# A change to a kernel

A Trainium2 kernel in raw Bass. Each change is traced through the code before it is run; then its result is given, and at the end why.

## The inputs

The reference program's inputs, by name, type and shape:

~~~text
L0_attn_x: float32 [1, 4096, 256]
L0_attn_Wq: float32 [256, 256]
L0_attn_bq: float32 [256]
L0_attn_Wk: float32 [256, 256]
L0_attn_bk: float32 [256]
L0_attn_Wv: float32 [256, 256]
L0_attn_bv: float32 [256]
L0_attn_Wo: float32 [256, 256]
L0_attn_bo: float32 [256]
L0_ffn_wqkv: float32 [2, 256, 1536]
L0_ffn_q_scale: float32 [2, 64]
L0_ffn_k_scale: float32 [2, 64]
L0_ffn_wo: float32 [2, 512, 256]
L0_ffn_ln_g: float32 [2, 256]
L0_ffn_ln_b: float32 [2, 256]
L0_ffn_w1: float32 [2, 256, 1364]
L0_ffn_b1: float32 [2, 1364]
L0_ffn_w2: float32 [2, 682, 256]
L0_ffn_b2: float32 [2, 256]
~~~

## The kernel

This version passes the check below. Parts that the changes do not touch are left out, as marked.

~~~python
import math
from contextlib import ExitStack, contextmanager
# ... lines 3 to 8 stand in the diff
ACT = mybir.ActivationFunctionType
AX = mybir.AxisListType
P = 128
S = 4096
E = 256
NT = S // P
C = 512
NC = S // C
TPC = C // P
EC = E // P
EPS = 1e-5
MASKED = -1e30
H, D = 16, 16
GH = 4
G = H // GH
DV = D + 1
NPART = 2
KQ = 3 * D
KM = KQ + NPART
ROWS = 64
VW = 32
VALL = (H - 1) * DV + VW
NPRE = 4
LH, LD = 8, 64
INNER = LH * LD
DEPTH = 2
HID = E * 4 * 2 // 3
HC = (HID + P - 1) // P
HP = HC * P
def repeat(eng, n, body):
    body(0)
    with eng.Fori(1, n) as c:
        body(c)
def upto(eng, s, n):
    if not isinstance(n, int) or n > 0:
        eng.wait_ge(s, n)
@contextmanager
def semaphores(nc, prefix=""):
    taken = []
    def sem(name):
        taken.append(nc.alloc_semaphore(prefix + name))
        return taken[-1]
# ... lines 51 to 57 left out
def project(nc, X, kst, qst, vall, consts, x, w_qkv, b_cols, b_v, cos, sin, ident, identb, mask_k, mask_q, k_parts, q_parts):
    with ExitStack() as ctx:
        def sb(name, shape, dt=F32):
            return ctx.enter_context(nc.sbuf_tensor(name, shape, dt))
        sem = ctx.enter_context(semaphores(nc, "p_"))
        id_sb, id_b, mk_sb, mq_sb = consts
# ... lines 64 to 81 left out
        parts = sb("pparts", [P, 2, 2 * NPART, C], F32R)
# ... lines 83 to 98 left out
        def _(sp):
# ... lines 100 to 105 left out
            def preload(c):
                for u in range(2):
                    sp.wait_ge(parts_out[u], 16 * 4 * (c + 1))
                load_k_block(sp, kst[0], k_parts, 0, c, pre_in)
                load_q_block(sp, qst[c], q_parts, 0, c, pre_in)
# ... lines 111 to 119 left out
            for dst, src in ((id_b, identb), (mk_sb, mask_k), (mq_sb, mask_q)):
# ... lines 121 to 124 left out
            for r in range(2):
                sp.dma_start(kst[0][ROWS * r + KQ:ROWS * r + KM, :, :].rearrange("a p (b n) -> a (p b) n", n=P).bitcast(F32),
# ... lines 127 to 151 left out
        def _(pool):
            def inverse(c):
                cols = slice(c * TPC, (c + 1) * TPC)
                pool.wait_ge(aggr_done, (c + 1) * TPC)
                pool.tensor_scalar(ve[:, cols], mv[:, cols, 1], EPS, None, ALU.add).then_inc(ve_done, 1)
# ... lines 157 to 163 left out
            pool.memset(kst[0][:, 0, :].bitcast(F32), 0.0).then_inc(kst_null, 1)
            inverse(0)
            pool.memset(kst[0][:, 1, :].bitcast(F32), 0.0).then_inc(kst_null, 1)
            inverse(1)
            for i in range(NPRE):
                pool.memset(qst[i][:, :, :].bitcast(F32), 0.0).then_inc(qst_null, 1)
            for c in range(NC):
                if c + 2 < NC:
                    inverse(c + 2)
                for u in range(2):
                    k = 2 * c + u
                    for s in range(2):
# ... lines 176 to 182 left out
                        pool.tensor_tensor(rot[:, u, s, :], t[:, u, 2 * s, :], t[:, u, 2 * s + 1, :],
                                           (ALU.subtract, ALU.add)[s]).then_inc(rot_done, 1)
                    for s in range(2 - u):
                        pool.wait_ge(rot_done, 2 * k + s + 1)
                        pool.wait_ge(hi_done, 2 * k + s + 1)
                        pool.tensor_tensor(parts[:, u, 2 + s, :], rot[:, u, s, :], parts[:, u, s, :].bitcast(F32), ALU.subtract
                                           ).then_inc(lo_pool, 1)
        @block.scalar
        def _(act):
# ... lines 192 to 234 left out
        def _(pe):
            def turn(c):
# ... lines 237 to 244 left out
            turn(0)
            pe.wait_ge(wh_done, 1)
            pe.wait_ge(wl_done, 1)
            for c in range(NC):
                b = c % 2
                for u in range(2):
# ... lines 251 to 260 left out
                    if u == 0 and c + 1 < NC:
                        turn(c + 1)
# ... lines 263 to 276 left out
        def _(dve):
# ... lines 278 to 292 left out
            def low(c):
                for e in range(EC):
                    dve.wait_ge(xh_done, c * EC + e + 1)
                    dve.tensor_tensor(xl[:, c % 2, e, :], ps_t[:, e, :], xh[:, c % 2, e, :].bitcast(F32), ALU.subtract
                                      ).then_inc(xl_done, 1)
            def rope(c, u):
                b = c % 2
                k = 2 * c + u
                for s in range(2):
                    dve.wait_ge(p_done, 2 * k + s + 1)
                    if u == 0 and s == 0:
                        dve.wait_ge(cs_in[b], 32 * (c // 2 + 1))
                    if c > 0:
                        dve.wait_ge(rot_done, 2 * (k - 2) + 2)
                    for i in range(2):
                        dve.scalar_tensor_tensor(out=t[:, u, s + 2 * i, :], in0=ps_p[u][:, s, :],
                                                 scalar=bc_sb[:, 2 * u + s:2 * u + s + 1], in1=cs[:, b, i ^ s, :],
                                                 op0=ALU.add, op1=ALU.mult).then_inc(rope_done, 1)
            def low_last(c):
                dve.wait_ge(rot_done, 4 * c + 4)
                dve.wait_ge(hi_done, 4 * c + 4)
                dve.tensor_tensor(parts[:, 1, 3, :], rot[:, 1, 1, :], parts[:, 1, 1, :].bitcast(F32), ALU.subtract
                                  ).then_inc(lo_dve, 1)
            measure(0)
            center(0)
            dve.wait_ge(wh_done, 1)
            dve.tensor_tensor(w_l[:, :, :], w_f[:, :, :], w_h[:, :, :].bitcast(F32), ALU.subtract).then_inc(wl_done, 1)
            measure(1)
            low(0)
            dve.wait_ge(bvh_done, 1)
            dve.tensor_tensor(bv_l[:, :], bv_sb[:, :], bv_h[:, :].bitcast(F32), ALU.subtract).then_inc(bvl_done, 1)
            dve.wait_ge(id_in, 32)
            dve.wait_ge(bvl_done, 1)
            dve.tensor_scalar(bv_l[:, :], bv_l[:, :], id_sb[:, 1:2], None, ALU.mult).then_inc(bvs_done, 1)
            dve.wait_ge(bvs_done, 1)
            dve.scalar_tensor_tensor(out=bv_m[:, :], in0=bv_h[:, :].bitcast(F32), scalar=id_sb[:, 0:1], in1=bv_l[:, :],
                                     op0=ALU.mult, op1=ALU.add).then_inc(bvm_done, 1)
            center(1)
            measure(2)
            for c in range(NC):
                rope(c, 0)
                if c > 0:
                    low_last(c - 1)
                if c + 1 < NC:
                    low(c + 1)
                if c + 2 < NC:
                    center(c + 2)
                rope(c, 1)
                if c + 3 < NC:
# ... lines 342 to 348 stand in the diff
    total = marks[-1]
    need = [0.0] * total
    for t in range(total):
        need[t] = float(max([marks[b] for b in range(len(order)) if starts[b] - AHEAD <= t]))
    for t in range(total - 2, -1, -1):
        need[t] = max(need[t], need[t + 1] - (1.25 if t < sum(sizes[:NC]) else 1.0))
# ... lines 355 to 374 stand in the diff
                turned += 1
            todo = []
        plan.append((b, todo))
    return first, plan
def load_k_block(eng, kst, k_parts, g, j, done):
    cols = slice(j * C, (j + 1) * C)
    kh = k_parts[g * GH:(g + 1) * GH, :, :, cols].rearrange("(p x) t d n -> x (t d) p n", x=2)
    for x in range(2):
        eng.dma_start(kst[ROWS * x:ROWS * x + 2 * D, :, cols].bitcast(F32), kh[x]).then_inc(done, 16)
        eng.dma_start(kst[ROWS * x + 2 * D:ROWS * x + KQ, :, cols].bitcast(F32), kh[x, 0:D]).then_inc(done, 16)
def load_q_block(eng, qst, q_parts, g, j, done):
    qh = q_parts[g * GH:(g + 1) * GH, :, :, j * C:(j + 1) * C].rearrange("(p x) t d n -> x (t d) p n", x=2)
    for x in range(2):
        eng.dma_start(qst[ROWS * x:ROWS * x + D, :, :].bitcast(F32), qh[x, 0:D]).then_inc(done, 16)
        eng.dma_start(qst[ROWS * x + D:ROWS * x + KQ, :, :].bitcast(F32), qh[x]).then_inc(done, 16)
def global_attention(nc, kst, qst, vall, consts, k_parts, q_parts, o_raw):
    with ExitStack() as ctx:
        def sb(name, shape, dt=F32):
            return ctx.enter_context(nc.sbuf_tensor(name, shape, dt))
        sem = ctx.enter_context(semaphores(nc))
        PAIRS = GH // 2
        QR, MR, SR, PR = 8, 2, 3, 3
        id_f, id_b, mk_sb, mq_sb = consts
        kst = kst + [sb("kst1", [P, PAIRS, S], F32R)]
        qst = qst + [sb(f"qst{i}", [P, PAIRS, C], F32R) for i in range(NPRE, QR)]
        one = sb("gone", [P, P])
        probs = sb("probs", [P, PR, GH, C])
# ... lines 402 to 409 stand in the diff
        ps_o = ctx.enter_context(nc.psum_tensor("ps_o", [P, C], F32))
        one_set, q_null, k_null, one_in = sem("g_one_set"), sem("g_q_null"), sem("g_k_null"), sem("g_one_in")
        zero_set = sem("g_zero_set")
        k_in = [[sem(f"g_k_in{h}_{j}") for j in range(NC)] for h in range(2)]
        q_in = [sem(f"g_q_in{i}") for i in range(QR)]
        m_in = [sem(f"g_m_in{i}") for i in range(QR)]
        max_scored = sem("g_max_scored")
        max_read = sem("g_max_read")
        negm_done = sem("g_negm_done")
        m1_done = sem("g_m1_done")
        split_done = sem("g_split_done")
        turned = sem("g_turned")
        mrow_done = sem("g_mrow_done")
        scored = sem("g_scored")
        exp_done = sem("g_exp_done")
        pv_done = sem("g_pv_done")
# ... lines 426 to 431 stand in the diff
        steps = [(b, g, j, i) for b, (g, j) in enumerate(order) for i in range(TPC * (j + 1))]
        NSTEP = len(steps)
        last_step = {st[0]: s for s, st in enumerate(steps)}
        stream = first + [u for _, todo in plan for u in todo]
# ... lines 436 to 441 stand in the diff
        def q_slot(b):
            return b % QR
        def q_use(b):
            return b // QR + 1
        def q_loads(b):
            return q_use(b) - (q_slot(b) < NPRE)
        def k_loads(g, j):
            return g // 2 + 1 - (g % 2 == 0 and j < NPRE)
        block = ctx.enter_context(nc.Block())
        def load_k(eng, g, j):
            load_k_block(eng, kst[g % 2], k_parts, g, j, k_in[g % 2][j])
        @block.sync
        def _(sp):
            def load_q(b):
                g, j = order[b]
                load_q_block(sp, qst[q_slot(b)], q_parts, g, j, q_in[q_slot(b)])
            for b in range(NPRE, QR):
# ... lines 459 to 483 stand in the diff
        def _(pool):
            pool.memset(zero[:, :], 0.0).then_inc(zero_set, 1)
            for i in range(NPRE, QR):
# ... lines 487 to 503 stand in the diff
                act.wait_ge(pv_done, 2 * last_step[b] + 2)
                if b >= 2:
                    act.wait_ge(o_out[b % 2], 16 * (b // 2))
                act.activation(o_sb[:, b % 2, :], ps_o[:, :], ACT.Copy).then_inc(o_done, 1)
            queue = []
            for s, (b, g, j, i) in enumerate(steps):
                off = max(0, i - TPC * j) * P
                if s >= PR:
                    act.wait_ge(pv_done, 2 * (s - PR) + 2)
                for h in range(GH):
                    n = GH * s + h
                    act.wait_ge(scored, n + 1)
                    act.activation(probs[:, s % PR, h, off:C], sslots[n % SR][:, off:C], ACT.Exp, scale=float(D) ** -0.5
                                   ).then_inc(exp_done, 1)
                if i == 0 and b > 0:
                    take_sums(b - 1)
                    if b % NC == 0 and b // NC + 1 < G:
                        queue = [(b // NC + 1, jj) for jj in range(NC)]
                elif queue:
                    load_k(act, *queue.pop(0))
            take_sums(NB - 1)
        @block.vector
        def _(dve):
            dve.memset(ps_o[:, :], 0.0).then_inc(o_zero, 1)
            for unit in stream:
                b = unit[1]
                g, j = order[b]
                slot = mslots[place[unit] % MR]
                if unit[0] == "max":
                    _, _, a, hp, cc = unit
                    n = max_at[unit]
                    width = P * (a + 1) if cc == j else C
                    dve.wait_ge(max_scored, n + 1)
                    h = a * GH + 2 * hp
                    dve.tensor_reduce(mp[b % 2][:, h:h + 2, cc:cc + 1], slot[:, :, 0:width], AX.X, ALU.max).then_inc(max_read, 1)
                    if n + 1 == max_last[b]:
                        dve.wait_ge(max_read, n + 1)
                        if b >= 2:
                            dve.wait_ge(split_done, b - 1)
                        dve.tensor_reduce(negm[:, b % 2, :], mp[b % 2][:, :, 0:j + 1], AX.X, ALU.max, negate=True
                                          ).then_inc(negm_done, 1)
                else:
# ... lines 546 to 552 stand in the diff
            seen_k = set()
            seen_q = set()
            def need_k(g, j):
                for jj in range(j + 1):
                    if (g, jj) not in seen_k:
                        seen_k.add((g, jj))
                        if g == 1 and jj == 0:
                            pe.wait_ge(one_in, 32)
                        if k_loads(g, jj):
                            pe.wait_ge(k_in[g % 2][jj], 16 * 4 * k_loads(g, jj))
            def do(unit):
                b = unit[1]
                g, j = order[b]
                n = place[unit]
                slot = mslots[n % MR]
                if n >= MR:
                    old = stream[n - MR]
                    if old[0] == "max":
                        pe.wait_ge(max_read, max_at[old] + 1)
                    else:
                        pe.wait_ge(mrow_done, old[1] + 1)
                if unit[0] == "max":
                    _, _, a, hp, cc = unit
                    if b not in seen_q:
                        seen_q.add(b)
                        if q_loads(b):
                            pe.wait_ge(q_in[q_slot(b)], 16 * 4 * q_loads(b))
                    need_k(g, cc)
                    width = P * (a + 1) if cc == j else C
                    for x in range(2):
                        rows = slice(ROWS * x, ROWS * x + ROWS)
                        last = pe.matmul(slot[:, x, 0:width], qst[q_slot(b)][rows, hp, a * P:(a + 1) * P],
                                         kst[g % 2][rows, hp, cc * C:cc * C + width], start=True, stop=True)
                    if cc == j:
                        for x in range(2):
                            last = pe.matmul(slot[:, x, a * P:width], id_b[:, :], mq_sb[:, :], start=False, stop=True,
                                             skip_group_check=True)
# ... lines 590 to 621 stand in the diff
                if half == 0:
# ... lines 623 to 628 stand in the diff
                    last = pe.matmul(ps_o[32 * h:32 * h + VW, lo:hi], vall[:, i, (g * GH + h) * DV:(g * GH + h) * DV + VW],
                                     probs[:, s % PR, h, lo:hi], start=(i == 0 and half == 0), stop=(s == last_step[b]),
                                     tile_position=(0, 32 * h), skip_group_check=True)
                last.then_inc(pv_done, 1)
            for unit in first:
                do(unit)
            score(0, 0)
# ... lines 636 to 649 stand in the diff
        def sb(name, shape, dt=F32):
            return ctx.enter_context(nc.sbuf_tensor(name, shape, dt))
        sem = ctx.enter_context(semaphores(nc))
        HH = H // 2
        wo_sb = sb("owo", [P, 2, E])
        bo_sb = sb("obo", [P, E])
        id_sb = sb("oid", [P, P])
        sel = sb("osel", [P, P, D])
        den = sb("oden", [P, C])
        rec = sb("orec", [P, C])
        raw = sb("oraw", [P, 2, S])
        on = sb("oon", [P, 2, 2, C])
        Y = sb("oy", [P, NT, E])
        ps_d = [ctx.enter_context(nc.psum_tensor(f"ops_d{i}", [P, C], F32)) for i in range(4)]
        ps_y = [ctx.enter_context(nc.psum_tensor(f"ops_y{i}", [P, 2, E], F32)) for i in range(4)]
        id_in, const_in, den_in = sem("o_id_in"), sem("o_const_in"), sem("o_den_in")
        raw_in = [sem(f"o_raw_in{c}") for c in range(NC)]
        sel_done = sem("o_sel_done")
        rec_done = sem("o_rec_done")
        bc_done = sem("o_bc_done")
        on_done = sem("o_on_done")
        y_done = sem("o_y_done")
        y_out = sem("o_y_out")
        y_stored = sem("o_y_stored")
        block = ctx.enter_context(nc.Block())
        @block.sync
        def _(sp):
            sp.dma_start(id_sb[:, :], ident).then_inc(id_in, 16)
            for c in range(NC):
                sp.dma_start(den[H * c:H * c + H, :], o_raw[:, c, D::32, :]).then_inc(den_in, 16)
            sp.dma_start(wo_sb[:, :, :], w_o).then_inc(const_in, 16)
            sp.dma_start(bo_sb[:, :], b_o).then_inc(const_in, 16)
            for c in range(NC):
                for g in range(G):
                    at = (g % 2) * GH * D
                    sp.dma_start(raw[at:at + GH * D, g // 2, c * C:(c + 1) * C],
                                 o_raw[g, c, :, :].rearrange("(h d) n -> h d n", d=32)[:, 0:D, :]).then_inc(raw_in[c], 16)
            for c in range(NC):
                sp.wait_ge(y_out, 2 * c + 2)
                sp.dma_start(y_rows[:, c * TPC:(c + 1) * TPC, :], Y[:, c * TPC:(c + 1) * TPC, :]).then_inc(y_stored, 16)
            sp.wait_ge(y_stored, 16 * NC)
        @block.scalar
        def _(act):
# ... lines 693 to 696 left out
        def _(pe):
# ... lines 698 to 723 left out
        def _(dve):
# ... lines 725 to 727 left out
            def weigh(c):
                dve.wait_ge(raw_in[c], 16 * G)
                for e in range(2):
                    n = 2 * c + e
                    dve.wait_ge(bc_done, n + 1)
                    if c >= 2:
                        dve.wait_ge(y_done, 2 * (c - 1))
                    dve.tensor_tensor(on[:, c % 2, e, :], raw[:, e, c * C:(c + 1) * C], ps_d[n % 4][:, :], ALU.mult).then_inc(on_done, 1)
            weigh(0)
            for c in range(NC):
                if c + 1 < NC:
                    weigh(c + 1)
                for b in range(2):
                    n = 2 * c + b
                    dve.wait_ge(y_done, n + 1)
                    dve.tensor_tensor(Y[:, TPC * c + 2 * b:TPC * c + 2 * b + 2, :], ps_y[n % 4][:, :, :],
                                      bo_sb[:, :].rearrange("p (o e) -> p o e", o=1).broadcast_to([P, 2, E]), ALU.add).then_inc(y_out, 1)
def local_attention_layer(nc, layer, X, w_qkv, w_o, rope, scale_cols, ident, identb, window_mask):
    with ExitStack() as ctx:
        def sb(name, shape, dt=F32):
            return ctx.enter_context(nc.sbuf_tensor(f"a{layer}_{name}", shape, dt))
        sem = ctx.enter_context(semaphores(nc, f"a{layer}_"))
        def psum(name, shape):
            return ctx.enter_context(nc.psum_tensor(f"a{layer}_{name}", shape, F32))
# ... lines 752 to 754 left out
        RW, PR, VR = 6, 4, 10
# ... lines 756 to 780 left out
        negm = sb("negm", [P, 2, RW * P], F32R)
        PT = sb("PT", [P, PR, 4, 2 * N2])
# ... lines 783 to 794 left out
        (xt_done, hh_done, hl_done, p_done, sq_done, rope_done, rot_done, ss_done, sse_done, sst_done, ssc_done, rn_done, rnx_done,
         bc_done, nrm_done, v_done, vc_done, s1_done, max_done, mh_done, ml_done, mt_done, nm_done, s2_done, exp_done,
# ... lines 797 to 812 left out
        def _(sp):
# ... lines 814 to 824 left out
        def _(pool):
# ... lines 826 to 829 left out
            def low_part(p, q):
                if live(p):
# ... lines 832 to 834 left out
                    pool.tensor_tensor(oT_lo[:, 2 * q:2 * q + 2, :].rearrange("p a b -> p (a b)"),
                                       on[:, 2 * q:2 * q + 2, :].rearrange("p a b -> p (a b)"),
                                       oT_hi[:, 2 * q:2 * q + 2, :].rearrange("p a b -> p (a b)").bitcast(F32), ALU.subtract
                                       ).then_inc(olo_done, 1)
            for k in range(NI + 4):
                low_part(k - 4, 1)
                if live(k):
                    for g in range(4):
# ... lines 843 to 846 left out
                        pool.tensor_tensor(rot[:, g, :, :].rearrange("p a b -> p (a b)"),
                                           t[:, n % 2, 0, :, :].rearrange("p a b -> p (a b)"),
                                           t[:, n % 2, 1, :, :].rearrange("p a b -> p (a b)"), ALU.add).then_inc(rot_done, 1)
# ... lines 850 to 856 left out
        def _(act):
# ... lines 858 to 863 left out
            def weights(kb):
                for b in range(2):
                    act.wait_ge(s2_done, kb + 1)
                    if b == 0 and kb >= PR:
                        act.wait_ge(av_done, 2 * (last_pair(kb - PR) + 1))
                    w = N2 if kb + 1 < NT else P
                    act.activation(PT[:, kb % PR, 2 * b:2 * b + 2, :].rearrange("p i (q c) -> p i q c", q=2)[:, :, :, 0:w],
                                   SU[:, 2 * b:2 * b + 2, :].rearrange("p i (q c) -> p i q c", q=2)[:, :, :, 0:w],
                                   ACT.Exp).then_inc(exp_done, 1)
            def turn_max(w):
# ... lines 874 to 876 left out
                act.activation(negm[:, :, (w % RW) * P:(w % RW + 1) * P], B7[:, 0:N2].rearrange("p (q c) -> p q c", q=2), ACT.Copy
# ... lines 878 to 937 left out
        def _(pe):
# ... lines 939 to 942 left out
            def mask_unit():
                for i in range(4):
                    pe.matmul(SU[:, i, :], idb_sb[:, :], mask[:, :], start=True, stop=False, skip_group_check=True)
            def score_max(w):
                if w >= 1:
                    pe.wait_ge(max_done, 2 * w)
                if w >= 3:
                    pe.wait_ge(exp_done, 2 * (w - 2))
                mask_unit()
                a = (w % RW) * P
                for q in range(2):
                    pe.wait_ge(nrm_done, 2 * (w // 2) + q + 1)
                    for d in range(2):
                        for at, off, n in (spans(w - 1, 2) if w else [(0, P, P)]):
                            for i in range(4):
                                rows = slice(32 * i, 32 * i + 32)
                                last = pe.matmul(SU[:, i, q * N2 + off:q * N2 + off + n], QK[rows, 4 * q + d, a:a + P],
                                                 QK[rows, 4 * q + 2 + d, at:at + n], start=False, stop=(d == 1),
                                                 tile_position=(32 * i, 0), skip_group_check=True)
                last.then_inc(s1_done, 1)
            def score_turned(kb):
                pe.wait_ge(max_done, 2 * min(kb + 3, NT))
                if kb >= 1:
                    pe.wait_ge(exp_done, 2 * kb)
# ... lines 967 to 970 left out
                for q in range(2):
                    for at, off, n in runs:
                        for i in range(4):
                            rows = slice(32 * i, 32 * i + 32)
                            pe.matmul(SU[:, i, q * N2 + off:q * N2 + off + n], row1[rows, :], negm[rows, q, at:at + n],
                                      start=False, stop=False, tile_position=(32 * i, 0), skip_group_check=True)
                for q in range(2):
                    for d in range(2):
                        for at, off, n in runs:
                            for i in range(4):
                                rows = slice(32 * i, 32 * i + 32)
                                last = pe.matmul(SU[:, i, q * N2 + off:q * N2 + off + n], QK[rows, 4 * q + 2 + d, a:a + P],
                                                 QK[rows, 4 * q + d, at:at + n], start=False, stop=(d == 1),
                                                 tile_position=(32 * i, 0), skip_group_check=True)
# ... lines 985 to 1013 left out
            def values(n):
# ... lines 1015 to 1019 left out
                else:
# ... lines 1021 to 1024 left out
                    elif k >= 1:
# ... lines 1026 to 1031 left out
            def weigh(p, q):
                k = p + 3
                pe.wait_ge(rope_done, 4 * (4 * min(k, NI - 1) + 2 + q + 1))
                if k >= NI:
                    pe.wait_ge(nrm_done, 2 * NI)
                if p >= 1:
                    pe.wait_ge(on_done, 2 * (p - 1) + q + 1)
                if q == 0:
                    pe.wait_ge(exp_done, 2 * (2 * p + 2))
                    pe.wait_ge(vc_done, 2 * p + 2)
                    pe.wait_ge(nm_done, min(2 * k - 1, NT))
                else:
                    pe.wait_ge(ssc_done, min(k + 1, NI))
                    if p >= 1:
                        pe.wait_ge(x2_done, p)
                sums = (B7, B6)[q]
                parts = [(kb, pc, oc, n) for kb, pc, oc, n in ((2 * p - 1, P, 0, P), (2 * p, 0, 0, N2), (2 * p + 1, 0, P, P))
                         if kb >= 0]
                for d in range(3):
                    for j, (kb, pc, oc, n) in enumerate(parts):
                        for i in range(4):
                            h = 4 * q + i
                            out = BP[q][32 * i:32 * i + 32, d, oc:oc + n] if d < 2 else sums[32 * i:32 * i + 32, oc:oc + n]
                            v = V[:, kb % VR, h * LD + HQ * d:h * LD + HQ * d + HQ] if d < 2 else ones[:, :]
                            last = pe.matmul(out, v, PT[:, kb % PR, i, q * N2 + pc:q * N2 + pc + n],
                                             start=(d != 1 and j == 0), stop=(j == len(parts) - 1),
                                             tile_position=(0, 32 * i), skip_group_check=True)
                last.then_inc(av_done, 1)
            for k in range(NI + 4):
# ... lines 1061 to 1072 left out
                if live(k - 4):
                    weigh(k - 4, 1)
# ... lines 1075 to 1115 left out
                if live(k):
                    pe.wait_ge(sq_done, 4 * k + 4)
                    pe.wait_ge(vc_done, 2 * k + 2)
                    for d in range(2):
                        for g in range(4):
                            last = pe.matmul(B6[32 * g:32 * g + 32, 0:N2], blocks[:, :], sq[:, g, d, :], start=(d == 0),
                                             stop=(d == 1), tile_position=(0, 32 * g), skip_group_check=True)
# ... lines 1123 to 1130 left out
                if live(k - 3):
                    weigh(k - 3, 0)
        @block.vector
        def _(dve):
# ... lines 1135 to 1141 left out
            dve.tensor_tensor(wq_lo[:, :, :].rearrange("p a b -> p (a b)"), stage[:, 0:EC * 3 * INNER],
                              wq_hi[:, :, :].rearrange("p a b -> p (a b)").bitcast(F32), ALU.subtract).then_inc(wl_done, 1)
# ... lines 1144 to 1146 left out
            dve.tensor_tensor(wo_lo[:, :, :].rearrange("p a b -> p (a b)"), stage[:, 0:OC * E],
                              wo_hi[:, :, :].rearrange("p a b -> p (a b)").bitcast(F32), ALU.subtract).then_inc(wl_done, 1)
            dve.wait_ge(nsc_done, 1)
            dve.wait_ge(set_done, 10)
            def row_max(w):
# ... lines 1152 to 1166 left out
                dve.scalar_tensor_tensor(out=lo, in0=mx[:, w % 2, :, :], scalar=-1.0, in1=hi.bitcast(F32),
                                         op0=ALU.mult, op1=ALU.subtract).then_inc(ml_done, 1)
            def turn(k, g):
# ... lines 1170 to 1194 left out
            for k in range(NI + 4):
                if win(2 * k - 3):
                    row_max(2 * k - 3)
                if live(k):
# ... lines 1199 to 1206 left out
                    dve.tensor_tensor(hT_lo[:, k % 2, :, 1:N2 + 1], B7[:, :].rearrange("p (e n) -> p e n", e=EC),
                                      hT_hi[:, k % 2, :, 1:N2 + 1].bitcast(F32), ALU.subtract).then_inc(hl_done, 1)
# ... lines 1209 to 1221 left out
                if live(k - 4):
# ... lines 1223 to 1225 left out
                    dve.tensor_tensor(xt, B6[:, :], xt, ALU.add).then_inc(x2_done, 1)
                if live(k):
                    turn(k, 0)
                    turn(k, 1)
                if win(2 * k - 2):
                    row_max(2 * k - 2)
                if live(k):
                    turn(k, 2)
                    turn(k, 3)
# ... lines 1235 to 1240 left out
def mlp_layer(nc, layer, X, w_1, w_2, b_1, ln_cols, b_2, ident, shift, carry):
    with ExitStack() as ctx:
        def sb(name, shape, dt=F32):
            return ctx.enter_context(nc.sbuf_tensor(f"m{layer}_{name}", shape, dt))
        sem = ctx.enter_context(semaphores(nc, f"m{layer}_"))
        def psum(name, shape):
            return ctx.enter_context(nc.psum_tensor(f"m{layer}_{name}", shape, F32))
# ... lines 1248 to 1279 left out
        def slots(eng, slot):
            slot(0)
            with eng.Fori(1, NC) as k:
                slot(k)
            slot(NC)
# ... lines 1285 to 1290 left out
        def _(sp):
# ... lines 1292 to 1298 left out
        def _(pool):
            pool.memset(half[:, :], -0.5).then_inc(half_set, 1)
            pool.wait_ge(half_set, 1)
            def slot(k):
# ... lines 1303 to 1306 left out
                if live(k - 1):
                    c = k - 1
                    for m in range(HC):
# ... lines 1310 to 1312 left out
                        pool.tensor_tensor(u_lo[:, m, :], uf[:, m % 2, :], u_hi[:, m, :].bitcast(F32), ALU.subtract
                                           ).then_inc(ul_done, 1)
            slots(pool, slot)
        @block.scalar
        def _(act):
# ... lines 1318 to 1322 left out
            def slot(k):
# ... lines 1324 to 1339 left out
            slots(act, slot)
        @block.tensor
        def _(pe):
# ... lines 1343 to 1345 left out
            def slot(k):
                if live(k):
                    upto(pe, hn_done, 2 * TPC * k)
                    for a in range(TPC):
                        first = isinstance(k, int) and k == 0 and a == 0
                        last = pe.matmul(bank_sh[:, a, :], sh_sb[:, :], tile(k, a)[:, :, P:E], start=True, stop=first)
                        if not first:
# ... lines 1353 to 1355 left out
                if live(c):
                    pe.wait_ge(hlo_done, c * EC + EC)
                    pe.wait_ge(hhi_done, c * EC + EC)
                    for m in range(HC):
                        for side in range(2):
# ... lines 1361 to 1364 left out
                            elif n == 0:
# ... lines 1366 to 1390 left out
            slots(pe, slot)
        @block.vector
        def _(dve):
            for i, (hi, lo, s, n) in enumerate(((w1_hi, w1_lo, w1_in, EC * 2 * HP), (w2_hi, w2_lo, w2_in, HC * E))):
                dve.wait_ge(wh_done, i + 1)
                dve.tensor_tensor(lo[:, :, :].rearrange("p a b -> p (a b)"), stage[:, 0:n],
                                  hi[:, :, :].rearrange("p a b -> p (a b)").bitcast(F32), ALU.subtract).then_inc(wl_done, 1)
            dve.wait_ge(const_in, 6 * 16)
            def slot(k):
                c = k - 1
                if live(k):
# ... lines 1402 to 1411 left out
                    dve.tensor_scalar(ve[:, :], mv[:, :, 1], EPS, None, ALU.add).then_inc(ve_done, 1)
                    dve.wait_ge(rs_done, k + 1)
                    upto(dve, th_done, k * EC)
                    for a in range(TPC):
                        dve.tensor_scalar(hn[:, a, 0:P], tile(k, a)[:, :, 0:P].rearrange("p a e -> p (a e)"), mv[:, a, 0:1],
                                          rstd[:, a:a + 1], ALU.subtract, ALU.mult).then_inc(hn_done, 1)
                        dve.tensor_scalar(hn[:, a, P:E], bank_sh[:, a, :], mv[:, a, 0:1],
                                          rstd[:, a:a + 1], ALU.subtract, ALU.mult).then_inc(hn_done, 1)
                if live(c):
                    upto(dve, x3_done, c * TPC)
                    for a in range(TPC):
                        dve.tensor_tensor(xb[:, a, :], tile(c, a).rearrange("p a e -> p (a e)"), b2_sb[:, :], ALU.add
                                          ).then_inc(xb_done, 1)
                    for m in range(HC):
# ... lines 1426 to 1432 left out
                        dve.scalar_tensor_tensor(out=uf[:, m % 2, :], in0=bank_u[(2 * m + 1) % UR][:, :],
                                                 scalar=b1_sb[:, m:m + 1], in1=gl[:, m % 2, :], op0=ALU.add, op1=ALU.mult
# ... lines 1435 to 1439 left out
                if live(k):
# ... lines 1441 to 1445 left out
                    for e in range(EC):
                        dve.wait_ge(hhi_done, k * EC + e + 1)
                        dve.tensor_tensor(h_lo[:, e, :], hf[:, e, :], h_hi[:, e, :].bitcast(F32), ALU.subtract
                                          ).then_inc(hlo_done, 1)
                if live(c):
# ... lines 1451 to 1453 left out
                    for a in range(TPC):
                        dve.tensor_tensor(tile(c, a).rearrange("p a e -> p (a e)"), bank_y[:, a, :], xb[:, a, :], ALU.add
                                          ).then_inc(x3_done, 1)
            slots(dve, slot)
def gate(nc, X, y_rows, x, out):
    with ExitStack() as ctx:
# ... lines 1460 to 1463 left out
        sem = ctx.enter_context(semaphores(nc))
# ... lines 1465 to 1470 left out
        def rows(d, c):
            return d[c * C:(c + 1) * C, :].rearrange("(a p) e -> p a e", p=P)
        @block.sync
        def _(sp):
            for c in range(NC):
                sp.dma_start(part(Y, c), part(y_rows, c)).then_inc(y_in[c], 16)
                sp.dma_start(part(x0, c), rows(x, c)).then_inc(x_in[c], 16)
            for c in range(NC):
                sp.wait_ge(sum_done, c + 1)
                sp.dma_start(rows(out, c), part(pr, c)).then_inc(stored, 16)
            sp.wait_ge(stored, 16 * NC)
        @block.scalar
        def _(act):
# ... lines 1484 to 1486 left out
        def _(dve):
            for c in range(NC):
# ... lines 1489 to 1493 left out
                dve.tensor_tensor(part(pr, c), part(sg, c), part(x0, c), ALU.add).then_inc(sum_done, 1)
def build(nc, t, out, stop=99):
    X = nc.alloc_sbuf_tensor("X", [P, NT, E], F32)
    y_rows = nc.dram_tensor("y_rows", [P, NT, E], F32).ap()
    k_parts = nc.dram_tensor("k_parts", [H, NPART, D, S], F32).ap()
    q_parts = nc.dram_tensor("q_parts", [H, NPART, D, S], F32).ap()
    o_raw = nc.dram_tensor("o_raw", [G, NC, P, C], F32).ap()
    with ExitStack() as ctx:
        def sb(name, shape, dt=F32):
            return ctx.enter_context(nc.sbuf_tensor(name, shape, dt))
        kst = [sb("kst0", [P, GH // 2, S], F32R)]
        qst = [sb(f"qst{i}", [P, GH // 2, C], F32R) for i in range(NPRE)]
        vall = sb("vall", [P, NT, VALL])
        consts = (sb("id_f", [P, P]), sb("id_b", [P, P], BF16), sb("mk_sb", [P, P], BF16), sb("mq_sb", [P, P], BF16))
        project(nc, X, kst, qst, vall, consts, t["x"], t["w_qkv"], t["b_cols"], t["b_v"], t["cos"], t["sin"], t["ident"],
                *(t[n].bitcast(BF16) for n in ("identb", "mask_k", "mask_q")), k_parts, q_parts)
        global_attention(nc, kst, qst, vall, consts, k_parts, q_parts, o_raw)
# ... lines 1511 to 1518 left out
def lay_out(inp):
# ... lines 1520 to 1524 left out
    def rows(w):
# ... lines 1526 to 1530 left out
    arr["w_qkv"] = rows(np.concatenate([wq[halves].T, wk[halves].T, wv.T], axis=1))
# ... lines 1532 to 1542 left out
    arr["w_o"] = rows(f["L0_attn_Wo"].T)
    arr["b_o"] = np.ascontiguousarray(np.broadcast_to(f["L0_attn_bo"], (P, E)))
    for l in range(DEPTH):
# ... lines 1546 to 1548 left out
        arr["w_lqkv" + n] = rows(np.concatenate([wqkv[:, by_half], wqkv[:, INNER + by_half], wqkv[:, 2 * INNER:]], axis=1)
                                 ).reshape(P, -1)
        arr["w_lo" + n] = rows(f["L0_ffn_wo"][l][by_half]).reshape(P, -1)
# ... lines 1552 to 1556 left out
        arr["w_1" + n] = rows(w1p.reshape(E, 2 * HP)).reshape(P, -1)
# ... lines 1558 to 1560 left out
        arr["w_2" + n] = rows(w2p).reshape(P, -1)
# ... lines 1562 to 1567 left out
    base = (hd.astype(np.float64) + 0.4 * LD) / (1.4 * LD)
    grow = base[None, :] ** ((np.arange(S)[:, None] - S // 2) / (P / 2.0))
# ... lines 1570 to 1577 left out
def kernel(**inputs):
# ... lines 1579 to 1582 left out
    t = {n: nc.dram_tensor("in_" + n, a.shape, mybir.dt.from_np(a.dtype), kind="ExternalInput").ap()
         for n, a in arrays.items()}
    out = nc.dram_tensor("out", (S, E), F32, kind="ExternalOutput").ap()
# ... lines 1586 to 1588 left out
~~~

## The check

Each version is built for the chip and then run in the instruction-level simulator with its race detector on. The run must end, and the outputs must be finite and agree with the reference within bounds. A version can fail by a data race, a semaphore race, a deadlock, NaN or inf, wrong values, a read of memory that it has not written, or a refusal by the build. The simulator fills memory that was never written with NaN and refuses most reads of bytes that still belong to an earlier tile.

## Change 1, to the kernel above

~~~diff
--- before.py
+++ after.py
@@ -3,6 +3,7 @@
 import concourse.bass as bass
 from concourse import mybir
 F32 = mybir.dt.float32
+I32 = mybir.dt.int32
 BF16 = mybir.dt.bfloat16
 F32R = mybir.dt.float32r
 ALU = mybir.AluOpType
@@ -342,7 +343,7 @@
                     measure(c + 3)
             low_last(NC - 1)
 def pace(order):
-    AHEAD = 6
+    AHEAD = 9
     sizes = [TPC * (j + 1) * (GH // 2) for g, j in order]
     marks = [sum(sizes[:b + 1]) for b in range(len(order))]
     starts = [m - n for m, n in zip(marks, sizes)]
@@ -355,20 +356,26 @@
     units = []
     for b, (g, j) in enumerate(order):
         units += [("max", b, a, hp, cc) for a in range(TPC) for hp in range(GH // 2) for cc in range(j + 1)]
+    LATE = 3
     sent, turned = 0, 0
+    full_at = {}
     first, plan = [], []
     for t in range(total):
         b = [x for x in range(len(order)) if starts[x] <= t][-1]
         todo = []
         if t:
-            while turned < len(order) and marks[turned] <= sent:
+            while turned < len(order) and marks[turned] <= sent and t >= full_at[turned] + LATE:
                 todo.append(("turn", turned))
                 turned += 1
         want = math.ceil(need[t])
         todo += units[sent:want]
         sent = max(sent, want)
+        for x in range(len(order)):
+            if x not in full_at and marks[x] <= sent:
+                full_at[x] = t
         if t == 0:
-            first = todo[:marks[0]] + [("turn", 0)] + todo[marks[0]:]
+            ahead = min(marks[0] + LATE, len(todo))
+            first = todo[:ahead] + [("turn", 0)] + todo[ahead:]
             turned = 1
             while turned < len(order) and marks[turned] <= sent:
                 first.append(("turn", turned))
@@ -402,8 +409,9 @@
         mp = [sb(f"mp{i}", [P, TPC * GH, NC]) for i in range(2)]
         negm = sb("negm", [P, 2, TPC * GH])
         zero = sb("mzero", [P, TPC * GH])
-        msplit = sb("msplit", [P, 2, TPC * GH, NPART], F32R)
-        mrow = sb("mrow", [GH * NPART, 2, C], F32R)
+        MROWS = GH * NPART * TPC
+        msplit = sb("msplit", [P, 2, GH, NPART, TPC], F32R)
+        mrow = sb("mrow", [MROWS, 2, P], F32R)
         o_sb = sb("o_sb", [P, 2, C])
         mslots = [ctx.enter_context(nc.psum_tensor(f"ps_m{i}", [P, 2, C], F32)) for i in range(MR)]
         sslots = [ctx.enter_context(nc.psum_tensor(f"ps_s{i}", [P, C], F32)) for i in range(SR)]
@@ -426,6 +434,7 @@
         o_done = sem("g_o_done")
         o_out = [sem(f"g_o_out{i}") for i in range(2)]
         o_zero = sem("g_o_zero")
+        trimmed = sem("g_trimmed")
         order = [(g, j) for g in range(G) for j in (range(NC) if g % 2 == 0 else reversed(range(NC)))]
         NB = len(order)
         first, plan = pace(order)
@@ -436,6 +445,11 @@
         place = {u: n for n, u in enumerate(stream)}
         max_at = {u: n for n, u in enumerate([u for u in stream if u[0] == "max"])}
         max_last = {u[1]: n + 1 for u, n in max_at.items()}
+        full_at = {u[1]: -1 for u in first if u[0] == "max"}
+        full_at.update({u[1]: t for t, (_, todo) in enumerate(plan) for u in todo if u[0] == "max"})
+        diagonal_steps = [s for s, (b, g, j, i) in enumerate(steps) if i >= TPC * j]
+        trim_at = {s: n for n, s in enumerate(diagonal_steps)}
+        pool_order = sorted([(full_at[b] + 1, 0, b) for b in range(NB)] + [(2 * s + 1, 1, s) for s in diagonal_steps])
         turn_time = {u[1]: -1 for u in first if u[0] == "turn"}
         turn_time.update({u[1]: t for t, (_, todo) in enumerate(plan) for u in todo if u[0] == "turn"})
         events = sorted([(turn_time[b], 0, b) for b in range(NB)] + [(2 * last_step[b] + 2, 1, b) for b in range(NB)])
@@ -459,25 +473,28 @@
                 load_k(sp, 0, b)
                 sp.wait_ge(q_null, b - NPRE + 1)
                 load_q(b)
-            sp.wait_ge(one_set, 1)
-            sp.wait_ge(k_null, 1)
-            for x in range(2):
-                sp.dma_start(kst[1][ROWS * x + KQ:ROWS * x + KM, :, :].rearrange("a p (b n) -> a (p b) n", n=P).bitcast(F32),
-                             one[:, :]).then_inc(one_in, 16)
-            for j in range(NC):
-                load_k(sp, 1, j)
+            def load_second_group():
+                sp.wait_ge(one_set, 1)
+                sp.wait_ge(k_null, 1)
+                for x in range(2):
+                    sp.dma_start(kst[1][ROWS * x + KQ:ROWS * x + KM, :, :].rearrange("a p (b n) -> a (p b) n", n=P).bitcast(F32),
+                                 one[:, :]).then_inc(one_in, 16)
+                for j in range(NC):
+                    load_k(sp, 1, j)
             for _, kind, b in events:
                 if kind == 0:
                     sp.wait_ge(mrow_done, b + 1)
                     for h in range(GH):
                         row = ROWS * (h % 2) + KQ
                         sp.dma_start(qst[q_slot(b)][row:row + NPART, h // 2, :].bitcast(F32),
-                                     mrow[NPART * h:NPART * h + NPART, b % 2, :].bitcast(F32)).then_inc(m_in[q_slot(b)], 16)
+                                     mrow[NPART * TPC * h:NPART * TPC * (h + 1), b % 2, :].bitcast(F32)).then_inc(m_in[q_slot(b)], 16)
                 else:
                     sp.wait_ge(o_done, b + 1)
                     sp.dma_start(o_raw[order[b][0], order[b][1], :, :], o_sb[:, b % 2, :]).then_inc(o_out[b % 2], 16)
                     if b + QR < NB:
                         load_q(b + QR)
+                    if b == 2:
+                        load_second_group()
             for i in range(2):
                 sp.wait_ge(o_out[i], 16 * (NB // 2))
         @block.gpsimd
@@ -487,17 +504,28 @@
                 pool.memset(qst[i][:, :, :].bitcast(F32), 0.0).then_inc(q_null, 1)
             pool.memset(one[:, :], 1.0).then_inc(one_set, 1)
             pool.wait_ge(zero_set, 1)
-            for b in range(NB):
-                p = b % 2
-                if b == 2:
-                    pool.memset(kst[1][:, :, :].bitcast(F32), 0.0).then_inc(k_null, 1)
-                pool.wait_ge(negm_done, b + 1)
-                if b >= 2:
-                    pool.wait_ge(turned, b - 1)
-                pool.tensor_tensor(msplit[:, p, :, 0], negm[:, p, :], zero[:, :], ALU.add).then_inc(m1_done, 1)
-                pool.wait_ge(m1_done, b + 1)
-                pool.tensor_tensor(msplit[:, p, :, 1], negm[:, p, :], msplit[:, p, :, 0].bitcast(F32), ALU.subtract
-                                   ).then_inc(split_done, 1)
+            for _, kind, n in pool_order:
+                if kind == 0:
+                    b, p = n, n % 2
+                    if b == 2:
+                        pool.memset(kst[1][:, :, :].bitcast(F32), 0.0).then_inc(k_null, 1)
+                    pool.wait_ge(negm_done, b + 1)
+                    if b >= 2:
+                        pool.wait_ge(turned, b - 1)
+                    by_head = negm[:, p, :].rearrange("q (a h) -> q h a", h=GH)
+                    pool.tensor_tensor(msplit[:, p, :, 0, :], by_head, zero[:, :].rearrange("q (h a) -> q h a", h=GH), ALU.add
+                                       ).then_inc(m1_done, 1)
+                    pool.wait_ge(m1_done, b + 1)
+                    pool.tensor_tensor(msplit[:, p, :, 1, :], by_head, msplit[:, p, :, 0, :].bitcast(F32), ALU.subtract
+                                       ).then_inc(split_done, 1)
+                else:
+                    _, _, j, i = steps[n]
+                    off = (i - TPC * j) * P
+                    for hp in range(PAIRS):
+                        pool.wait_ge(exp_done, GH * n + 2 * hp + 2)
+                        corner = probs[:, n % PR, 2 * hp:2 * hp + 2, off:off + P]
+                        pool.affine_select(corner, corner, pattern=[[0, 2], [1, P]], compare_op=ALU.is_ge, fill=0.0, base=0,
+                                           channel_multiplier=-1).then_inc(trimmed, 1)
         @block.scalar
         def _(act):
             def take_sums(b):
@@ -546,7 +574,7 @@
                     dve.wait_ge(turned, b + 1)
                     if b >= 2:
                         dve.wait_ge(m_in[q_slot(b - 2)], 16 * GH * q_use(b - 2))
-                    dve.tensor_copy(mrow[:, b % 2, :], slot[0:GH * NPART, 0, :]).then_inc(mrow_done, 1)
+                    dve.tensor_copy(mrow[:, b % 2, :], slot[0:MROWS, 0, 0:P]).then_inc(mrow_done, 1)
         @block.tensor
         def _(pe):
             pe.wait_ge(o_zero, 1)
@@ -590,32 +618,21 @@
                     last.then_inc(max_scored, 1)
                 else:
                     pe.wait_ge(split_done, b + 1)
-                    for a in range(TPC):
-                        last = pe.matmul(slot[0:GH * NPART, 0, a * P:(a + 1) * P],
-                                         msplit[:, b % 2, a * GH:(a + 1) * GH, :].rearrange("p h t -> p (h t)").bitcast(F32),
-                                         id_f[:, :], start=True, stop=True)
-                    last.then_inc(turned, 1)
+                    pe.matmul(slot[0:MROWS, 0, 0:P], msplit[:, b % 2, :, :, :].rearrange("p h t a -> p (h t a)").bitcast(F32),
+                              id_f[:, :], start=True, stop=True).then_inc(turned, 1)
             def score(s, hp):
                 b, g, j, i = steps[s]
                 off = max(0, i - TPC * j) * P
                 if i == 0 and hp == 0:
                     pe.wait_ge(m_in[q_slot(b)], 16 * GH * q_use(b))
                     need_k(g, j)
-                diagonal = i >= TPC * j
                 for x in range(2):
                     n = GH * s + 2 * hp + x
                     if n >= SR:
                         pe.wait_ge(exp_done, n - SR + 1)
                     rows = slice(ROWS * x, ROWS * x + ROWS)
-                    last = pe.matmul(sslots[n % SR][:, off:C], kst[g % 2][rows, hp, i * P:(i + 1) * P],
-                                     qst[q_slot(b)][rows, hp, off:C], start=True, stop=True)
-                    if not diagonal:
-                        last.then_inc(scored, 1)
-                if diagonal:
-                    for x in range(2):
-                        n = GH * s + 2 * hp + x
-                        pe.matmul(sslots[n % SR][:, off:off + P], id_b[:, :], mk_sb[:, :], start=False, stop=True,
-                                  skip_group_check=True).then_inc(scored, 1)
+                    pe.matmul(sslots[n % SR][:, off:C], kst[g % 2][rows, hp, i * P:(i + 1) * P],
+                              qst[q_slot(b)][rows, hp, off:C], start=True, stop=True).then_inc(scored, 1)
             def weigh(s, half):
                 b, g, j, i = steps[s]
                 off = max(0, i - TPC * j) * P
@@ -623,6 +640,8 @@
                     if i == 0 and b > 0:
                         pe.wait_ge(o_done, b)
                     pe.wait_ge(exp_done, GH * s + GH)
+                    if s in trim_at:
+                        pe.wait_ge(trimmed, PAIRS * (trim_at[s] + 1))
                 mid = (off + C) // 2
                 lo, hi = ((off, mid), (mid, C))[half]
                 for h in range(GH):
@@ -636,14 +655,13 @@
             score(0, 1)
             for t, (_, todo) in enumerate(plan):
                 s, hp = t // 2, t % 2
-                if hp:
-                    weigh(s, 0)
-                elif s >= 1:
-                    weigh(s - 1, 1)
+                if s >= 1:
+                    weigh(s - 1, hp)
                 if s + 1 < NSTEP:
                     score(s + 1, hp)
                 for unit in todo:
                     do(unit)
+            weigh(NSTEP - 1, 0)
             weigh(NSTEP - 1, 1)
 def project_out(nc, y_rows, o_raw, w_o, b_o, ident):
     with ExitStack() as ctx:
~~~

### Trace

1. Hunks in order.
   - `I32` is a name only.
   - `pace`: AHEAD goes from 6 to 9, and `LATE = 3` delays turns.
   - `msplit` becomes [128,2,4,2,4] and `mrow` becomes [32,2,128], which is 1024 B per partition against 4096 B.
   - Semaphore `trimmed` is new, as are `full_at`, `trim_at` and `pool_order`.
   - SP: the kst[1] loads move behind the store of b=2, and the mrow DMA source is 8 rows of 128.
   - Pool: splits use the new layout, and `affine_select` runs on `probs`.
   - DVE copies 32 x 128 from the slot.
   - PE: one turn matmul, no mask matmul, a `trimmed` wait, and `weigh` moves later.

2. Pace, start. Sizes are 8,16,24,...,64 and marks 8,24,48,80,120. The need at t=15 is 48, at t=39 it is 80, at t=71 it is 120. Going back at 1.25 a step gives need[0] = 31.25, so 32 units. `first` is 11 units, turn 0, 21 units, turn 1. Blocks 0 and 1 are full at 0 and block 2 at t=14, so its turn is at t=17. Its first `score` is at starts-2 = 22.

3. Pace, general. Block b is full by starts[b]-9, so its turn comes by starts[b]-6, before the score at starts[b]-2. After t=288 the slope is 1, and the lead is 9+64 = 73 units. From the start of (1,1), sizes 16+8+8+16+24 = 72, so the lead reaches five blocks ahead, inside QR=8. `load_q(b + QR)` comes in time.

4. Turn layout. `negm` column is a*4+h. `"q (a h) -> q h a"` yields [128,4,4], the output `msplit[:, p, :, 0, :]` is the same shape, and `zero` is viewed as 4x4. The matmul has lhsT [128,32], rhs `id_f` [128,128] and output [32,128], within one bank. Row h*8+t*4+a holds part t of head h, row-tile a. DVE copies `slot[0:MROWS, 0, 0:P]`, all of it just written.

5. Is the DMA right with source [8,128] and destination [2,512]? Both have 1024 elements. Flat order is t, then a*128+n, on both sides, so element order agrees. The `one[:, :]` copy already pairs [2,64,128] with [128,128], so differing shapes of equal count are accepted there. Here the last dims differ too; the Trainium skill does not say how the builder matches them. SBUF partitions come from dim 0 on each side, so no illegal partition step appears. This remains a small doubt. Four DMAs still make 64 per use of `m_in`.

6. Mask. Probs are key on partitions, query on free. `pattern=[[0, 2], [1, P]]`, multiplier -1, is_ge keeps n - p >= 0, i.e. query >= key. `off` is (i-TPC*j)*128, the diagonal corner, and earlier columns are not used. Max units still add `mq_sb`, so the maximum is causal. Can an unmasked exponent overflow? It is a quarter of the score difference, plus, from block 8 on, a quarter of an offset per query left by the slot's old m rows, which `load_q_block` does not rewrite. With D=16 and normalised inputs, 88 is far off. Pool touches SBUF only, so PSUM access is not involved.

7. Trim ordering. For step s, ACT increments `exp_done` four times; Pool waits 4s+2 and then 4s+4 before touching heads 0-1 and 2-3. ACT's later heads write disjoint bytes. PE waits `PAIRS * (trim_at[s] + 1)` before half 0, and half 1 follows on the same queue. ACT reuses slot s%3 only after `pv_done` 2(s-3)+2, which follows the trimmed wait.

8. Weigh order. t=2: weigh(0,0); t=3: weigh(0,1); at a middle s, weigh(s-1,0) is at 2s and weigh(s-1,1) at 2s+1. At t=total-1, weigh(NSTEP-2,1) runs, and the two tail calls finish. The pv order is unchanged. Exp of step s+1 needs weigh(s-2,1), at t=2s-1, before score(s+1,1) at 2s+1 asks for `exp_done` 4s+5.

9. Does `take_sums` close a cycle? At the first step s of block b, ACT waits `pv_done` 2s, i.e. weigh(s-1,1) at 2s+1. Before it PE needs at most 4s+3 exps, and ACT has already done 4s+4. weigh(s,0) at 2s+2 then waits `o_done`, which ACT supplies.

10. Does the Pool order close a cycle? Trim s has key 2s+1; PE needs it at 2s+2. Splits ahead of it have full_at <= 2s, already issued by PE. Such a split of b also waits for the turn of b-2, at about full_at[b-2]+3. Blocks b-1 and b hold at least 24 units in most places and 16 at the smallest bound, with at most 1.25 units per step, so the turn falls well before full_at[b]. At the start, split 2 (key 15) wants turn 0, in `first`. Trims ahead of a split have 2s < full_at, scored at 2s-1. The turn waiting on that split is at full_at+3 or later. In `first`, splits 0 and 1 have key 0, before trim 0 with key 1.

11. SP order. The store event of b has key starts[b+1], while the real last weigh is one later. Turn b+2 and its `m_in` are needed at starts[b+2]-2, at least 6 later, so SP waiting one extra slot blocks nothing. `o_out` for b-2 is likewise issued before `take_sums(b)`.

12. kst[1]. The Pool memset sits before split 2 (key 15). SP waits `k_null` after `o_done` 3, whose trims (s=20..23, keys from 41) follow it in Pool order. DMAs follow the memset by that wait. The first group 1 max unit is near t=229 and waits `one_in` 32 and `k_in`. SP issues the load near t=49. ACT's reload for group 3 comes at b=16, after all group 1 reads.

13. Buffer reuse with later turns. `negm[b%2]` waits `split_done` b-1, `msplit` waits `turned` b-1, and `mrow` waits `m_in` of b-2. The m rows of qst are written after turn b, which follows all max units of b. The next unit in the slot waits `mrow_done`.

14. Weighing. PSUM still uses 4+3+1 banks and SBUF shrinks. No fault is found. The riskiest new access is Pool's in-place trim of `probs`, closed by `pe.wait_ge(trimmed, PAIRS * (trim_at[s] + 1))`. The remaining doubt is the reshaping DMA of step 5. The forecast is a pass.

Verdict before the run: it passes the check (chance of passing: 85 in 100).

### Result

The version passed the check.

## Why change 1 passed

A near version deadlocked:

~~~text
DeadlockException: Deadlock detected!
simulate(): machine quiescent with 62 timeline(s) still parked — deadlock:
  core 0 I-10649: parked on SemWait { wait: SyncWait { sync_type: semaphore, id: 129, ant_name: Some("g_m_in0"), wait_mode: sem_ge_imm, wait_value: Some(64), wait_reg: None }, receive_overhead_ns: 29 }
  core 0 I-1637: parked on SemWait { wait: SyncWait { sync_type: semaphore, id: 102, ant_name: Some("g_k_null"), wait_mode: sem_ge_imm, wait_value: Some(1), wait_reg: None }, receive_overhead_ns: 0 }
[cut]
~~~

From that version to this one:

~~~diff
--- before.py
+++ after.py
@@ -474,11 +474,12 @@
                 sp.wait_ge(q_null, b - NPRE + 1)
                 load_q(b)
-            sp.wait_ge(one_set, 1)
-            sp.wait_ge(k_null, 1)
-            for x in range(2):
-                sp.dma_start(kst[1][ROWS * x + KQ:ROWS * x + KM, :, :].rearrange("a p (b n) -> a (p b) n", n=P).bitcast(F32),
-                             one[:, :]).then_inc(one_in, 16)
-            for j in range(NC):
-                load_k(sp, 1, j)
+            def load_second_group():
+                sp.wait_ge(one_set, 1)
+                sp.wait_ge(k_null, 1)
+                for x in range(2):
+                    sp.dma_start(kst[1][ROWS * x + KQ:ROWS * x + KM, :, :].rearrange("a p (b n) -> a (p b) n", n=P).bitcast(F32),
+                                 one[:, :]).then_inc(one_in, 16)
+                for j in range(NC):
+                    load_k(sp, 1, j)
             for _, kind, b in events:
                 if kind == 0:
@@ -493,4 +494,6 @@
                     if b + QR < NB:
                         load_q(b + QR)
+                    if b == 2:
+                        load_second_group()
             for i in range(2):
                 sp.wait_ge(o_out[i], 16 * (NB // 2))
~~~

The riskiest part is the new `pool_order` loop combined with SP's in-order queue. Pool clears kst[1] and increments `k_null` just before split 2. With `full_at[2]` = 13, that split has key 14. The trims of steps 0 to 3 have keys 1, 3, 5 and 7, so they come first.

Trim 0 waits `exp_done`. That needs `scored`, and `score(0, 0)` first waits `m_in[0]` for 64. SP raises that only inside the `events` loop.

In the near version SP waits `k_null` before that loop. The message shows two of the parked waits, `g_m_in0` at 64 and `g_k_null` at 1; likely they are PE's and SP's. The closing link, Pool at a trim's `exp_done`, is read from the code, as the list is cut.

Here `load_second_group()` runs under `if b == 2:` after the store of block 2. By then SP has served the earlier turns, and `sp.wait_ge(o_done, b + 1)` implies that block 2's trims (s=20..23, keys 41 to 47) are done, hence the earlier memset too. The first unit of group 1 is issued at t=228, long after key 48. The old Pool loop had no trims, so there the early `k_null` wait was safe. The deciding rule comes from the code: an in-order queue must not wait on work that needs its own later DMA.

On a chip. No chip run of this version is shown, and a pass in the simulator leaves that open.

The trace in hindsight. The forecast was right. Step 12, with step 10's Pool order, decided it, though neither traced the cycle that an early `k_null` wait would make. Step 2 is false in "block 2 at t=14, so its turn is at t=17": `need[13]` = 80 - 26*1.25 = 47.5 rounds up to 48, so the block is full at 13 and turned at 16. Steps 10 and 12 repeat it as "key 15"; the key is 14. Keys 1 to 7 still precede it, so the conclusions stand. The pass settles step 5's doubt about the reshaping DMA, for the build and simulator. Step 6's "88 is far off" rested on a guess about the data.

To carry over. When new waits are put into one engine's queue ahead of an existing increment, follow each waiter of that increment and check that its queue does not still hold, further on, the DMA those new waits need.
